# Per-slot completion semaphores for the layer 0 row scatter, with matching waits on the vector and sync engines

A Trainium2 kernel in raw Bass, reviewed for correctness before it was run.

## The reference

~~~python
import numpy as np
import jax
import jax.numpy as jnp
def _softmax(x, axis=-1):
    return jax.nn.softmax(x, axis=axis)
def _gelu(x):
    return jax.nn.gelu(x, approximate=True)
def _silu(x):
    return jax.nn.silu(x)
def _sigmoid(x):
    return jax.nn.sigmoid(x)
def _layernorm(x, axis=-1, eps=1e-05):
    m = jnp.mean(x, axis=axis, keepdims=True)
    v = jnp.var(x, axis=axis, keepdims=True)
    return (x - m) / jnp.sqrt(v + eps)
def _scatter_add(tgt, idx, src, axis=0):
    return tgt.at[idx].add(src)
def _segment_sum(src, seg, n):
    return jax.ops.segment_sum(src, seg, n)
kernel_name = 'mk_flamingo_gated_d2_seqx_r8_ba69bd'
def setup_inputs(seed: int=0):
    np.random.seed(seed)
    _w = jnp.asarray
    def _rec_inputs():
        import jax
        import jax.numpy as jnp
        _rk = jax.random.key(seed)
        x = -0.0002928 + 1 * jax.random.normal(jax.random.fold_in(_rk, 1), (128, 64, 128), jnp.float32)
        _lenS = 64 - jax.random.randint(jax.random.fold_in(_rk, 7), (128,), 0, max(1, 64 // 4) + 1, jnp.int32)
        _lenS2 = 64 - jax.random.randint(jax.random.fold_in(_rk, 8), (128,), 0, max(1, 64 // 4) + 1, jnp.int32)
        _ctx_1024P = jax.random.normal(jax.random.fold_in(_rk, 11), (128, 16, 128), jnp.float32)
        _ctx_1024c = jax.random.dirichlet(jax.random.fold_in(_rk, 511), 0.3 * jnp.ones((16,), jnp.float32), (128, 64))
        _ctx_1024t = jnp.einsum('bsk,bkd->bsd', _ctx_1024c, _ctx_1024P)
        _ctx_1024t = _ctx_1024t * jax.lax.rsqrt(jnp.mean(jnp.square(_ctx_1024t)) + 1e-12) * 0.953939
        ctx_1024 = -1.39393e-06 + 0.999914 * (_ctx_1024t + 0.3 * jax.random.normal(jax.random.fold_in(_rk, 611), (128, 64, 128), jnp.float32))
        _validS = jnp.arange(64)[None, :] < _lenS[:, None]
        _validS2 = jnp.arange(64)[None, :] < _lenS2[:, None]
        _causal = jnp.tril(jnp.ones((64, 64), dtype=bool))
        mask_Bx1x1xS2_if1 = jnp.where(jnp.ones((128, 1, 1, 64), dtype=bool), 1, 0).astype(jnp.int32)
        _g = jax.random.normal(jax.random.fold_in(_rk, 9001), (2, 2), jnp.float32)
        _g = jnp.sign(_g) * jnp.maximum(jnp.abs(_g), 1.0) + (_g == 0) * 1.0
        g_xattn = _g[0]
        g_ffn = _g[1]
        return (x, ctx_1024, mask_Bx1x1xS2_if1, g_xattn, g_ffn)
    x, ctx_1024, mask_Bx1x1xS2_if1, g_xattn, g_ffn = _rec_inputs()
    def _L0_xattn_setup():
        import jax, jax.numpy as jnp
        import numpy as np
        D_MODEL = 128
        N_HEADS = 16
        D_K = D_MODEL // N_HEADS
        WINDOW = 128
        NEG = -1000000000.0
        key = jax.random.key(seed)
        ks = jax.random.split(key, 11)
        B, S = (2, 256)
        scale = 1.0 / np.sqrt(D_MODEL)
        inp = {'Q': jax.random.normal(ks[0], (B, S, D_MODEL), jnp.float32), 'K': jax.random.normal(ks[1], (B, S, D_MODEL), jnp.float32), 'V': jax.random.normal(ks[2], (B, S, D_MODEL), jnp.float32), 'Wq': jax.random.normal(ks[3], (D_MODEL, D_MODEL), jnp.float32) * scale, 'bq': jnp.zeros((D_MODEL,), jnp.float32), 'Wk': jax.random.normal(ks[4], (D_MODEL, D_MODEL), jnp.float32) * scale, 'bk': jnp.zeros((D_MODEL,), jnp.float32), 'Wv': jax.random.normal(ks[5], (D_MODEL, D_MODEL), jnp.float32) * scale, 'bv': jnp.zeros((D_MODEL,), jnp.float32), 'Wo': jax.random.normal(ks[6], (D_MODEL, D_MODEL), jnp.float32) * scale, 'bo': jnp.zeros((D_MODEL,), jnp.float32)}
        return inp
    _L0_xattn_all = _L0_xattn_setup()
    _L0_xattn_in = {k: v for k, v in _L0_xattn_all.items() if k in ('Wq', 'bq', 'Wk', 'bk', 'Wv', 'bv', 'Wo', 'bo')}
    del _L0_xattn_all
    def _L0_ffn_setup():
        import jax, jax.numpy as jnp
        import numpy as np
        B, S, D, F, E, K = (4, 256, 128, 512, 8, 2)
        key = jax.random.key(seed)
        ks = jax.random.split(key, 6)
        std = 0.02
        x = jax.random.normal(ks[0], (B, S, D), dtype=jnp.float32)
        router_w = jax.random.normal(ks[1], (E, D), dtype=jnp.float32) * std
        W1 = jax.random.normal(ks[2], (E, D, F), dtype=jnp.float32) * std
        b1 = jnp.zeros((E, F), dtype=jnp.float32)
        W2 = jax.random.normal(ks[3], (E, F, D), dtype=jnp.float32) * std
        b2 = jnp.zeros((E, D), dtype=jnp.float32)
        return {'x': x, 'router_w': router_w, 'W1': W1, 'b1': b1, 'W2': W2, 'b2': b2}
    _L0_ffn_all = _L0_ffn_setup()
    _L0_ffn_in = {k: v for k, v in _L0_ffn_all.items() if k in ('router_w', 'W1', 'b1', 'W2', 'b2')}
    del _L0_ffn_all
    def _L1_xattn_setup():
        import jax, jax.numpy as jnp
        import numpy as np
        EMBED = 128
        HEADS = 16
        HEAD_DIM = EMBED // HEADS
        B, S = (4, 256)
        key = jax.random.key(seed)
        ks = jax.random.split(key, 8)
        values = jax.random.normal(ks[0], (B, S, EMBED), dtype=jnp.float32)
        keys_in = jax.random.normal(ks[1], (B, S, EMBED), dtype=jnp.float32)
        query = jax.random.normal(ks[2], (B, S, EMBED), dtype=jnp.float32)
        mask = jnp.ones((B, 1, 1, S), dtype=jnp.int32)
        sc = 1.0 / np.sqrt(HEAD_DIM)
        Wv = jax.random.normal(ks[3], (HEAD_DIM, HEAD_DIM), dtype=jnp.float32) * sc
        Wk = jax.random.normal(ks[4], (HEAD_DIM, HEAD_DIM), dtype=jnp.float32) * sc
        Wq = jax.random.normal(ks[5], (HEAD_DIM, HEAD_DIM), dtype=jnp.float32) * sc
        Wo = jax.random.normal(ks[6], (EMBED, EMBED), dtype=jnp.float32) * (1.0 / np.sqrt(EMBED))
        bo = jnp.zeros((EMBED,), dtype=jnp.float32)
        return {'values': values, 'keys': keys_in, 'query': query, 'mask': mask, 'Wv': Wv, 'Wk': Wk, 'Wq': Wq, 'Wo': Wo, 'bo': bo}
    _L1_xattn_all = _L1_xattn_setup()
    _L1_xattn_in = {k: v for k, v in _L1_xattn_all.items() if k in ('Wv', 'Wk', 'Wq', 'Wo', 'bo')}
    del _L1_xattn_all
    def _L1_ffn_setup():
        import jax, jax.numpy as jnp
        import numpy as np
        D_MODEL = 128
        E = 4
        MIN_E = 1
        TH_LO = 0.5
        TH_HI = 2.0
        key = jax.random.key(seed)
        ks = jax.random.split(key, 12)
        B, N, D, H = (4, 256, D_MODEL, 2 * D_MODEL)
        s = 0.02
        return {'x': jax.random.normal(ks[0], (B, N, D), dtype=jnp.float32), 'gate_w': jax.random.normal(ks[1], (D, E), dtype=jnp.float32) * s, 'gate_b': jnp.zeros((E,), dtype=jnp.float32), 'dp_w1': jax.random.normal(ks[2], (D, D // 2), dtype=jnp.float32) * s, 'dp_b1': jnp.zeros((D // 2,), dtype=jnp.float32), 'dp_w2': jax.random.normal(ks[3], (D // 2, 1), dtype=jnp.float32) * s, 'dp_b2': jnp.zeros((1,), dtype=jnp.float32), 'ew1': jax.random.normal(ks[4], (E, D, H), dtype=jnp.float32) * s, 'eb1': jnp.zeros((E, H), dtype=jnp.float32), 'ew2': jax.random.normal(ks[5], (E, H, D), dtype=jnp.float32) * s, 'eb2': jnp.zeros((E, D), dtype=jnp.float32)}
    _L1_ffn_all = _L1_ffn_setup()
    _L1_ffn_in = {k: v for k, v in _L1_ffn_all.items() if k in ('gate_w', 'gate_b', 'dp_w1', 'dp_b1', 'dp_w2', 'dp_b2', 'ew1', 'eb1', 'ew2', 'eb2')}
    del _L1_ffn_all
    return {'x': x, 'ctx_1024': ctx_1024, 'mask_Bx1x1xS2_if1': mask_Bx1x1xS2_if1, 'g_xattn': g_xattn, 'g_ffn': g_ffn, 'L0_xattn_Wq': _L0_xattn_in['Wq'], 'L0_xattn_bq': _L0_xattn_in['bq'], 'L0_xattn_Wk': _L0_xattn_in['Wk'], 'L0_xattn_bk': _L0_xattn_in['bk'], 'L0_xattn_Wv': _L0_xattn_in['Wv'], 'L0_xattn_bv': _L0_xattn_in['bv'], 'L0_xattn_Wo': _L0_xattn_in['Wo'], 'L0_xattn_bo': _L0_xattn_in['bo'], 'L0_ffn_router_w': _L0_ffn_in['router_w'], 'L0_ffn_W1': _L0_ffn_in['W1'], 'L0_ffn_b1': _L0_ffn_in['b1'], 'L0_ffn_W2': _L0_ffn_in['W2'], 'L0_ffn_b2': _L0_ffn_in['b2'], 'L1_xattn_Wv': _L1_xattn_in['Wv'], 'L1_xattn_Wk': _L1_xattn_in['Wk'], 'L1_xattn_Wq': _L1_xattn_in['Wq'], 'L1_xattn_Wo': _L1_xattn_in['Wo'], 'L1_xattn_bo': _L1_xattn_in['bo'], 'L1_ffn_gate_w': _L1_ffn_in['gate_w'], 'L1_ffn_gate_b': _L1_ffn_in['gate_b'], 'L1_ffn_dp_w1': _L1_ffn_in['dp_w1'], 'L1_ffn_dp_b1': _L1_ffn_in['dp_b1'], 'L1_ffn_dp_w2': _L1_ffn_in['dp_w2'], 'L1_ffn_dp_b2': _L1_ffn_in['dp_b2'], 'L1_ffn_ew1': _L1_ffn_in['ew1'], 'L1_ffn_eb1': _L1_ffn_in['eb1'], 'L1_ffn_ew2': _L1_ffn_in['ew2'], 'L1_ffn_eb2': _L1_ffn_in['eb2']}
def reference(x, ctx_1024, mask_Bx1x1xS2_if1, g_xattn, g_ffn, L0_xattn_Wq, L0_xattn_bq, L0_xattn_Wk, L0_xattn_bk, L0_xattn_Wv, L0_xattn_bv, L0_xattn_Wo, L0_xattn_bo, L0_ffn_router_w, L0_ffn_W1, L0_ffn_b1, L0_ffn_W2, L0_ffn_b2, L1_xattn_Wv, L1_xattn_Wk, L1_xattn_Wq, L1_xattn_Wo, L1_xattn_bo, L1_ffn_gate_w, L1_ffn_gate_b, L1_ffn_dp_w1, L1_ffn_dp_b1, L1_ffn_dp_w2, L1_ffn_dp_b2, L1_ffn_ew1, L1_ffn_eb1, L1_ffn_ew2, L1_ffn_eb2):
    import jax
    import jax.numpy as jnp
    def _L0_xattn_ref(Q, K, V, Wq, bq, Wk, bk, Wv, bv, Wo, bo):
        import jax, jax.numpy as jnp
        import numpy as np
        D_MODEL = 128
        N_HEADS = 16
        D_K = D_MODEL // N_HEADS
        WINDOW = 128
        NEG = -1000000000.0
        B, S, _ = Q.shape
        q = Q @ Wq + bq
        k = K @ Wk + bk
        v = V @ Wv + bv
        q = q.reshape(B, S, N_HEADS, D_K).transpose(0, 2, 1, 3)
        k = k.reshape(B, S, N_HEADS, D_K).transpose(0, 2, 1, 3)
        v = v.reshape(B, S, N_HEADS, D_K).transpose(0, 2, 1, 3)
        scores = jnp.einsum('bhqd,bhkd->bhqk', q, k) / jnp.sqrt(jnp.float32(D_K))
        rel = jnp.arange(S)[None, :] - jnp.arange(S)[:, None]
        win = (rel >= -WINDOW) & (rel <= WINDOW)
        scores = jnp.where(win[None, None], scores, NEG)
        probs = jax.nn.softmax(scores, axis=-1)
        out = jnp.einsum('bhqk,bhkd->bhqd', probs, v)
        out = out.transpose(0, 2, 1, 3).reshape(B, S, D_MODEL)
        return out @ Wo + bo
    def _L0_ffn_ref(x, router_w, W1, b1, W2, b2):
        import jax, jax.numpy as jnp
        import numpy as np
        B, S, D, F, E, K = (4, 256, 128, 512, 8, 2)
        logits = jnp.einsum('bsd,ed->bse', x, router_w)
        probs = jax.nn.softmax(logits, axis=-1)
        top_p, top_i = jax.lax.top_k(probs, K)
        top_p = top_p / (jnp.sum(top_p, axis=-1, keepdims=True) + 1e-08)
        out = jnp.zeros_like(x)
        for e in range(E):
            w_e = jnp.sum(jnp.where(top_i == e, top_p, 0.0), axis=-1)
            h = jax.nn.gelu(jnp.einsum('bsd,df->bsf', x, W1[e]) + b1[e])
            y = jnp.einsum('bsf,fd->bsd', h, W2[e]) + b2[e]
            out = out + w_e[..., None] * y
        return out
    def _L1_xattn_ref(values, keys, query, mask, Wv, Wk, Wq, Wo, bo):
        import jax, jax.numpy as jnp
        import numpy as np
        EMBED = 128
        HEADS = 16
        HEAD_DIM = EMBED // HEADS
        B, S = (4, 256)
        n = query.shape[0]
        vl, kl, ql = (values.shape[1], keys.shape[1], query.shape[1])
        h, d = (HEADS, HEAD_DIM)
        v = values.reshape(n, vl, h, d)
        k = keys.reshape(n, kl, h, d)
        q = query.reshape(n, ql, h, d)
        v = jnp.einsum('nlhd,ed->nlhe', v, Wv)
        k = jnp.einsum('nlhd,ed->nlhe', k, Wk)
        q = jnp.einsum('nlhd,ed->nlhe', q, Wq)
        energy = jnp.einsum('nqhd,nkhd->nhqk', q, k)
        energy = jnp.where(mask == 0, jnp.float32(-1e+20), energy)
        attn = jax.nn.softmax(energy / jnp.sqrt(jnp.float32(EMBED)), axis=3)
        out = jnp.einsum('nhql,nlhd->nqhd', attn, v).reshape(n, ql, h * d)
        return out @ Wo.T + bo
    def _L1_ffn_ref(x, gate_w, gate_b, dp_w1, dp_b1, dp_w2, dp_b2, ew1, eb1, ew2, eb2):
        import jax, jax.numpy as jnp
        import numpy as np
        D_MODEL = 128
        E = 4
        MIN_E = 1
        TH_LO = 0.5
        TH_HI = 2.0
        B, N, D = x.shape
        xf = x.reshape(B * N, D)
        T = B * N
        h = jax.nn.relu(xf @ dp_w1 + dp_b1)
        entropy = jax.nn.softplus(h @ dp_w2 + dp_b2)[:, 0]
        norm = jnp.clip((entropy - TH_LO) / (TH_HI - TH_LO), 0.0, 1.0)
        k_tok = jnp.clip(jnp.round(MIN_E + norm * (E - MIN_E)).astype(jnp.int32), MIN_E, E)
        logits = xf @ gate_w + gate_b
        top_logits, top_idx = jax.lax.top_k(logits, E)
        pos = jnp.arange(E)
        sel = pos[None, :] < k_tok[:, None]
        masked = jnp.where(sel, top_logits, -jnp.inf)
        w_top = jax.nn.softmax(masked, axis=-1)
        dense_w = jnp.zeros((T, E), dtype=xf.dtype).at[jnp.arange(T)[:, None], top_idx].set(w_top)
        hid = jax.nn.relu(jnp.einsum('td,edh->teh', xf, ew1) + eb1[None, :, :])
        y = jnp.einsum('teh,ehd->ted', hid, ew2) + eb2[None, :, :]
        out = jnp.einsum('te,ted->td', dense_w, y)
        return out.reshape(B, N, D)
    x = x + jnp.tanh(g_xattn[0]) * _L0_xattn_ref(_layernorm(x, axis=-1), ctx_1024, ctx_1024, L0_xattn_Wq, L0_xattn_bq, L0_xattn_Wk, L0_xattn_bk, L0_xattn_Wv, L0_xattn_bv, L0_xattn_Wo, L0_xattn_bo)
    x = x + jnp.tanh(g_ffn[0]) * _L0_ffn_ref(_layernorm(x, axis=-1), L0_ffn_router_w, L0_ffn_W1, L0_ffn_b1, L0_ffn_W2, L0_ffn_b2)
    x = x + jnp.tanh(g_xattn[1]) * _L1_xattn_ref(ctx_1024, ctx_1024, _layernorm(x, axis=-1), mask_Bx1x1xS2_if1, L1_xattn_Wv, L1_xattn_Wk, L1_xattn_Wq, L1_xattn_Wo, L1_xattn_bo)
    x = x + jnp.tanh(g_ffn[1]) * _L1_ffn_ref(_layernorm(x, axis=-1), L1_ffn_gate_w, L1_ffn_gate_b, L1_ffn_dp_w1, L1_ffn_dp_b1, L1_ffn_dp_w2, L1_ffn_dp_b2, L1_ffn_ew1, L1_ffn_eb1, L1_ffn_ew2, L1_ffn_eb2)
    return x
_drawn_inputs = setup_inputs
def setup_inputs(seed=0):
    import zlib
    import numpy as np
    out = dict(_drawn_inputs(seed))
    spreads = {'g_ffn': (-1.0, 0.6),
     'L0_xattn_bq': (0.0, 0.373),
     'L0_xattn_bk': (0.0, 0.8),
     'L0_xattn_bv': (0.0, 0.1),
     'L0_xattn_bo': (0.0, 0.1),
     'L0_ffn_b1': (0.0, 0.575),
     'L0_ffn_b2': (0.0, 0.1),
     'L1_xattn_bo': (0.0, 0.1),
     'L1_ffn_gate_b': (0.0, 0.1),
     'L1_ffn_dp_b1': (0.0, 0.1),
     'L1_ffn_eb1': (0.0, 0.55),
     'L1_ffn_eb2': (0.0, 0.1)}
    factors = {}
    for name, (base, spread) in spreads.items():
        noise = np.random.default_rng([zlib.crc32(name.encode()), seed]).standard_normal(out[name].shape)
        drawn = base * np.exp(spread * noise) if base else spread * noise
        out[name] = jnp.asarray(drawn.astype(out[name].dtype))
    for name, factor in factors.items():
        out[name] = (out[name] * factor).astype(out[name].dtype)
    return out
~~~

## The kernel before

This version failed with a semaphore race:

~~~text
SemaphoreRace: DVE (I-6257) waits for semaphore $155 scattered >= 64, which can be met by Pool (I-1585) (incremented it to 16), Pool (I-1588) (incremented it to 32), Pool (I-1591) (incremented it to 48), Pool (I-1594) (incremented it to 64) and also by Pool (I-1627) (incremented it to 144), Pool (I-1630) (incremented it to 160), Pool (I-1633) (incremented it to 176), Pool (I-1636) (incremented it to 192): on hardware the wait may pass after either.
~~~

Parts that the change does not touch are left out, as marked.

~~~python
import numpy as np
import concourse.bass as bass
from concourse import mybir
from contextlib import ExitStack
F32 = mybir.dt.float32
F32R = mybir.dt.float32r
BF16 = mybir.dt.bfloat16
I32 = mybir.dt.int32
ALU = mybir.AluOpType
ACT = mybir.ActivationFunctionType
AX = mybir.AxisListType.X
P = 128
B, S, DM = 128, 64, 128
H, DK = 16, 8
TOK = B * S
TILES = TOK // P
GROUPS = TILES // 2
GT = 2 * P
VW = 2 * DK + 2
E0, F0 = 8, 512
FB0 = F0 // P
E1, F1 = 4, 256
FB1 = F1 // P
CH = 512
HD1 = DM // 2
ET = 256
NT = 2 * TOK // ET + E0
RE = TOK + ET
EPS = 1e-5
BIG = 3e38
NEG = -1e20
SCALES = (DK ** -0.5, DM ** -0.5)
ROUND = 12582912.0
C_ID, C_TRI, C_IND = 0, 128, 256
C_BLK = 384
C_DESC = C_BLK + 4
C_BASE = C_DESC + E0
C_ROW = C_BASE + E0
C_THR = C_ROW + NT
C_TIE = C_THR + TOK // ET
C_ALL = C_TIE + E1 * E1
# ... lines 42 to 55 left out
def at(u, k, mult=1, add=0, per=2):
    if isinstance(u, int):
        return mult * (per * u + k) + add
    return u * (per * mult) + (mult * k + add)
SETUP, LATE = 16 * 8, 16 * 12
STEPS = 8
LOOP0, LOOP1 = 12, 28
MAIN = GROUPS - STEPS
RB = 4
TAIL = {25: 29, 27: 31, 29: 33, 31: 34}
LAST_ROWS = {29: (20,), 30: (21, 22), 31: (23, 24), 32: (25, 26), 33: (27,), 34: (28, 29), 35: (30, 31)}
BLOCKS = MAIN // RB + len(TAIL)
def carry(touch, value):
    if not isinstance(value, int):
        touch()
class Group:
    def __init__(self, u, k, layer):
        self.u, self.k, self.layer, self.par = u, k, layer, k % 2
    def plus(self, d):
        return Group(self.u, self.k + d, self.layer)
    def real(self):
        return not isinstance(self.u, int) or 0 <= self.k < GROUPS
    def at(self, mult=1, add=0):
        return at(self.u, self.k, mult, add, STEPS)
    def count(self, mult=1, add=0):
        return at(self.u, self.k, mult, add + mult * GROUPS * self.layer, STEPS)
    def half_count(self):
        return self.u * (8 * STEPS) + 16 * (self.k // 2 + 1 + GROUPS // 2 * self.layer)
    def in_main(self):
        return not isinstance(self.u, int) or self.k < MAIN
    def ends_block(self):
        return self.k % RB == RB - 1 if self.in_main() else self.k % 2 == 1
    def block(self, add=0):
        if self.in_main():
            return self.u * (STEPS // RB) + (self.k // RB + add)
        return MAIN // RB + (self.k - MAIN) // 2 + add
    def block_tiles(self):
        if self.in_main():
            return 2 * RB, self.u * (2 * STEPS) + 2 * RB * (self.k // RB)
        return 4, 2 * (self.k - 1)
def ln_step(g):
    return at(g.u, g.k, 1, 3 + g.layer * (GROUPS + 4), STEPS)
def wait(eng, sem, value):
    if not isinstance(value, int) or value > 0:
        eng.wait_ge(sem, value)
def build(nc, A, out):
    with ExitStack() as ctx:
        def sb(name, shape, dt=F32):
            return ctx.enter_context(nc.sbuf_tensor(name, shape, dt))
        def sem(name):
            return ctx.enter_context(nc.semaphore(name))
        ps_s = ctx.enter_context(nc.psum_tensor("ps_s", [P, 4, 512], F32))
        ps_p = ctx.enter_context(nc.psum_tensor("ps_p", [P, 2, 512], F32))
        ps_m = ctx.enter_context(nc.psum_tensor("ps_m", [P, 2, 512], F32))
        x = sb("x", [P, TILES, DM])
        xn3T = sb("xn3T", [P, TOK])
        cst = sb("cst", [P, C_ALL])
        tri = sb("tri", [P, P], BF16)
        ones = sb("ones", [P, P], BF16)
        ind = sb("ind", [2, P], BF16)
        negm = sb("negm", [2, TILES, S], BF16)
        wq = [sb(f"wq{i}", [P, DM]) for i in range(2)]
        wk = [sb(f"wk{i}", [P, DM]) for i in range(2)]
# ... lines 119 to 146 left out
        PT = [sb(f"PT{i}", [P, 512]) for i in range(4)]
        rden = sb("rden", [P, 2, 8, 2])
        On = [sb(f"On{i}", [P, 2, DM]) for i in range(2)]
        OT = [sb(f"OT{i}", [P, GT]) for i in range(2)]
# ... lines 151 to 154 left out
        mhalf, eps4, spare, spare_v = sb("mhalf", [P, 4]), sb("eps4", [P, 4]), sb("spare", [1, 5]), sb("spare_v", [1, 4])
        lgb = sb("lgb", [P, 2 * RB, E0])
        m1 = sb("m1", [P, 2 * RB])
        dlt = sb("dlt", [P, 2 * RB, E0])
        cand = sb("cand", [P, 2 * RB, E0])
        top = sb("top", [P, 2 * RB])
# ... lines 161 to 183 left out
        jump = sb("jump", [P, E0])
        moved = Pr[1][:, 0, 0:2 * TILES].rearrange("p (s n) -> p s n", s=2)
        cge = Pr[0][:, 2, 0:E0 * TOK // ET].rearrange("p (e n) -> p e n", e=E0)
        tge, tjump = (Pr[0][0:1, i, 0:NT * (E0 - 1)].rearrange("p (n e) -> p n e", e=E0 - 1) for i in range(2))
# ... lines 188 to 204 left out
        EX = 2 * F0 + 2 * FB0 * ET
# ... lines 206 to 209 left out
        b2a = late(EX, E0 * DM)
        d_all = late(EX + E0 * DM, TILES * E0).rearrange("p (t e) -> p t e", e=E0)
        xn2r = late(0, 2 * STEPS * DM).rearrange("p (s t d) -> p s t d", s=STEPS, t=2)
        assert 2 * STEPS * DM + TILES * S <= EX and EX + E0 * DM + TILES * E0 <= TOK
        maskn = late(2 * STEPS * DM, TILES * S)[0:2, :].bitcast(I32).rearrange("b (t k) -> b t k", t=TILES)
        b1s = [sb(f"b1s{i}", [P, FB0]) for i in range(4)]
        ysb = [w1a[:, 2 * GT * i:2 * GT * (i + 1)].rearrange("p (s t d) -> p s t d", s=2, t=2) for i in range(2)]
        gi = [sb(f"gi{i}", [P, 4], I32) for i in range(2)]
        t1 = sb("t1", [P, 2, HD1])
        t2 = sb("t2", [P, 2, HD1])
        z_all = sb("z_all", [P, TILES])
        gl = sb("gl", [P, TILES, E1])
        big = [Pr[i][:, 0:2, :].rearrange("p a (t e f) -> p (a t) e f", e=E1, f=E1) for i in range(2)]
        sel = Pr[0][:, 2, 0:TILES * E1].rearrange("p (t e) -> p t e", e=E1)
        we = sb("we", [P, TILES, E1])
        ent, ent2, gmx, kt = (sb(n, [P, TILES]) for n in ("ent", "ent2", "gmx", "kt"))
        hD = [Kbd[i][:, :, :, :].rearrange("p a b k -> p (a b k)").rearrange("p (f t) -> p f t", f=FB1)
              for i in range(2)]
        lists = nc.dram_tensor("lists", [E0 * RE, DM], F32, kind="Internal").ap()
        louts = nc.dram_tensor("louts", [NT * ET, DM], F32, kind="Internal").ap()
# ... lines 230 to 233 left out
        bank6, bank7 = ps_m[:, 0, :], ps_m[:, 1, :]
        lg_bank, kq_bank, rk_bank, v_bank = (ps_s[:, i, :] for i in range(4))
        setup_in, late_in, x_in0, x_in1, experts_in = (sem(n) for n in (
            "setup_in", "late_in", "x_in0", "x_in1", "experts_in"))
        ctx_in = [sem("ctx_in0"), sem("ctx_in1")]
        kbd_in = [sem("kbd_in0"), sem("kbd_in1")]
        folded_done, folded_ready = sem("folded_done"), sem("folded_ready")
        tanh_done, consts_done, wo_scaled, bv_done, orow_done = (sem(n) for n in (
            "tanh_done", "consts_done", "wo_scaled", "bv_done", "orow_done"))
        lnq_st, lnq_mv, xn_ready = (sem(n) for n in ("lnq_st", "lnq_mv", "xn_ready"))
        lnf_st, lnf_mv, xn2_ready = (sem(n) for n in ("lnf_st", "lnf_mv", "xn2_ready"))
        ln_ve, ln_rs = sem("ln_ve"), sem("ln_rs")
        xt_done, kq_done, v_done, s_done, pt_done, pv_done = (sem(n) for n in (
            "xt_done", "kq_done", "v_done", "s_done", "pt_done", "pv_done"))
        ot_done, out_done, xt2_done, lg_done, rk_done = (sem(n) for n in (
            "ot_done", "out_done", "xt2_done", "lg_done", "rk_done"))
        xnT_ready, kq_ready, v_ready = (sem(n) for n in ("xnT_ready", "kq_ready", "v_ready"))
        max_done, sub_done, exp_done, pt_ready = (sem(n) for n in ("max_done", "sub_done", "exp_done", "pt_ready"))
        rec_done, on_ready, ot_ready, xc_ready, x1_ready = (sem(n) for n in (
            "rec_done", "on_ready", "ot_ready", "xc_ready", "x1_ready"))
        xn2T_ready, lg_read, gate_step = (sem(n) for n in ("xn2T_ready", "lg_read", "gate_step"))
        route, hot_ready, rank_read, seen_ready, pos_ready, scattered = (sem(n) for n in (
            "route", "hot_ready", "rank_read", "seen_ready", "pos_ready", "scattered"))
        place2, place_ready, move_step = sem("place2"), sem("place_ready"), sem("move_step")
        cnt_done, cnti_ready, plan_step, plan_ready, zeros_in = (sem(n) for n in (
            "cnt_done", "cnti_ready", "plan_step", "plan_ready", "zeros_in"))
        dexp_done, w_step, w_ready = (sem(n) for n in ("dexp_done", "w_step", "w_ready"))
        rows_in = [sem(f"rows_in{i}") for i in range(4)]
        rows_out = [sem("rows_out0"), sem("rows_out1")]
        w1_ready, w2_ready, xinT_ready, yo_ready = (sem(n) for n in ("w1_ready", "w2_ready", "xinT_ready", "yo_ready"))
        b2_ready = sem("b2_ready")
        et_done, h_done, gelu_done, y_done = (sem(n) for n in ("et_done", "h_done", "gelu_done", "y_done"))
        gathered = [sem("gathered0"), sem("gathered1")]
        gi_ready, comb_step, comb_done = (sem(n) for n in ("gi_ready", "comb_step", "comb_done"))
        ent_step, ent_act, gates_step, gates_act, gates_ready = (sem(n) for n in (
            "ent_step", "ent_act", "gates_step", "gates_act", "gates_ready"))
        xinTh_ready, w1l_ready = sem("xinTh_ready"), sem("w1l_ready")
        v_in = sem("v_in")
        v1_split, x_split = sem("v1_split"), sem("x_split")
        h1_done, relu_done, y1_done, acc_b, acc_y, out_st = (sem(n) for n in (
            "h1_done", "relu_done", "y1_done", "acc_b", "acc_y", "out_st"))
        drained = {
            "OT": (ot_ready, 1, 1), "OUT": (x1_ready, 1, 1), "O0": (on_ready, 2, 1), "O1": (on_ready, 2, 2),
            "XT": (xnT_ready, 1, 1),
# ... lines 278 to 284 left out
        def bank_free(pe, bank, g, name):
            names = jobs(bank, g)
            i = [n for n, _ in names].index(name)
            before = names[:i]
            for back in range(1, 4):
                before = before or jobs(bank, g.plus(-back))
            if not before:
                return
            last, m = before[-1]
            s_, mult, add = drained[last]
            pe.wait_ge(s_, m.count(mult, add))
        def scores_read(pe, g, q):
            pe.wait_ge(sub_done, (g if g.real() else Group(0, GROUPS - 1, g.layer)).count(4, q + 1))
        def steps(eng, layer, step):
            for s in range(-4, LOOP0):
                step(Group(0, s, layer))
            with eng.Fori(0, (LOOP1 - LOOP0) // STEPS) as u:
                for k in range(STEPS):
                    step(Group(u, LOOP0 + k, layer))
            for s in range(LOOP1, GROUPS + 4):
                step(Group(0, s, layer))
        def router_due(g, off, tail_off):
            b = g.plus(off)
            if b.real() and b.in_main() and b.ends_block():
                return b
            if isinstance(g.u, int):
                for end, at_step in TAIL.items():
                    if tail_off is not None and g.k == at_step + tail_off:
                        return Group(0, end, g.layer)
            return None
        def sl(t, n=1):
            return slice(t, t + n) if isinstance(t, int) else bass.ds(t, n)
        block = ctx.enter_context(nc.Block())
        @block.sync
        def _(sp):
            def load_ctx(g):
                wait(sp, v_done, g.count(1, -1))
                tokens = sl(g.at(2 * GT), 2 * GT)
                sp.dma_start(ctxg[g.par][:, :, :, :].rearrange("p b i k -> p (b i k)"),
                             A["ctxT"][:, tokens]).then_inc(ctx_in[g.par], 16)
                if g.layer == 1:
                    sp.wait_ge(s_done, g.count(4, -4))
                    for h in range(H):
                        rows = slice(DK * h, DK * h + DK)
                        sp.dma_start(Kbd[g.par][rows, :, h % 4, :],
                                     A["ctxT"][rows, tokens].rearrange("p (b i k) -> p b i k", b=4, i=2)[:, :, 0, :]
                                     ).then_inc(kbd_in[g.par], 16)
            xv = A["x"].rearrange("(t p) d -> p t d", p=P)
            sp.dma_start(x[:, 0:8, :], xv[:, 0:8, :]).then_inc(x_in0, 16)
            for dst, src in ((cst[:, :], A["consts"]), (gates[:, :], A["gates"].partition_broadcast(P)),
                             (wo[0][:, :], A["L0_xattn_Wo"]), (bcol[:, :], A["bcol"]),
                             (bo[0][:, :], A["L0_xattn_bo"].partition_broadcast(P)), (wk[0][:, :], A["L0_xattn_Wk"]),
                             (wq[0][:, :], A["L0_xattn_Wq"]), (wv[0][:, :], A["L0_xattn_Wv"])):
                sp.dma_start(dst, src).then_inc(setup_in, 16)
            for par in range(2):
                load_ctx(Group(0, par, 0))
            sp.dma_start(x[:, 8:TILES, :], xv[:, 8:TILES, :]).then_inc(x_in1, 16)
            for dst, src in ((wr0[:, :], A["wr0"]), (maskn, A["mask"].rearrange("(t b) k -> b t k", b=2)),
                             (bo[1][:, :], A["L1_xattn_bo"].partition_broadcast(P)), (wo[1][:, :], A["wo1"]),
# ... lines 344 to 348 left out
                             (db2[:, :], A["L1_ffn_dp_b2"].partition_broadcast(P))):
                sp.dma_start(dst, src).then_inc(late_in, 16)
            def step(g):
                if g.plus(2).real() and (g.layer or not isinstance(g.u, int) or g.k >= 0):
                    load_ctx(g.plus(2))
                if g.layer == 0 and isinstance(g.u, int) and g.k == 0:
                    for dst, src in ((w1a[:, :].rearrange("p (e f) -> p e f", e=E0), A["L0_ffn_W1"].rearrange("e d f -> d e f")),
                                     (w2a[:, :].rearrange("p (e f d) -> p (e f) d", e=E0, f=FB0),
                                      A["L0_ffn_W2"].rearrange("e (f p) d -> p (e f) d", p=P)),
                                     (b1a[:, :], A["b1a"]),
                                     (b2a, A["b2a"].partition_broadcast(P)),
                                     (c1[:, :], A["c1"]),
                                     (c2[:, :, :].rearrange("p e d -> p (e d)"), A["c2"].partition_broadcast(P))):
                        sp.dma_start(dst, src).then_inc(experts_in, 16)
            steps(sp, 0, step)
            sp.wait_ge(cnti_ready, 1)
            for e in range(E0):
                n = sp.value_load(cnti[0:1, e:e + 1], min_val=0, max_val=TOK)
                sp.dma_start(lists[bass.ds(n + e * RE, ET), :].rearrange("(p b) d -> p (b d)", p=P),
                             zero[:, :]).then_inc(zeros_in, 16)
            sp.wait_ge(zeros_in, 16 * E0)
            sp.wait_ge(plan_ready, 1)
            sp.wait_ge(scattered, 16 * 2 * TILES)
            def load_rows(u, k):
                wait(sp, et_done, at(u, k, 1, -3, 4))
                r = sp.value_load(tri_row[0:1, sl(at(u, k, per=4))], min_val=0, max_val=E0 * RE - ET)
                sp.dma_start(xin[k % 4], lists[bass.ds(r, ET), :].rearrange("(t p) d -> p t d", p=P)).then_inc(
                    rows_in[k % 4], 16)
            for k in range(4):
                load_rows(0, k)
            with sp.Fori(1, NT // 4) as u:
                for k in range(4):
                    load_rows(u, k)
            sp.wait_ge(yo_ready, NT)
            for dst, src in ((v1.rearrange("p (e f) -> p e f", e=E1), A["L1_ffn_ew1"].rearrange("e d f -> d e f")),
                             (v2.rearrange("p (e f d) -> p (e f) d", e=E1, f=FB1),
                              A["L1_ffn_ew2"].rearrange("e (f p) d -> p (e f) d", p=P))):
                sp.dma_start(dst, src).then_inc(v_in, 16)
            steps(sp, 1, step)
            ov = out.rearrange("(t p) d -> p t d", p=P)
            def store_out(c):
                sp.wait_ge(acc_y, c * (4 * E1) + 4 * E1)
                sp.dma_start(ov[:, sl(c * 4, 4), :], x[:, sl(c * 4, 4), :]).then_inc(out_st, 16)
            with sp.Fori(0, TILES // 4) as c:
                store_out(c)
            sp.wait_ge(out_st, 16 * (TILES // 4))
        @block.gpsimd
        def _(pool):
# ... lines 397 to 406 left out
            def rows_plus_constant(g):
                if g.layer == 0:
                    if isinstance(g.u, int) and g.k == 4:
                        pool.wait_ge(x_in1, 16)
                else:
                    pool.wait_ge(comb_done, g.at(2, 2))
                wait(pool, x1_ready, g.count(1, -1))
                nc.gpsimd.tensor_tensor(xc[g.par][:, :, :], x[:, sl(g.at(2), 2), :],
                                        orow[g.layer][:, :].unsqueeze(1).to_broadcast([P, 2, DM]),
                                        ALU.add).then_inc(xc_ready, 1)
            def scatter(g):
                pool.wait_ge(pos_ready, g.block(1))
                pool.wait_ge(xn2_ready, g.count(2, 2))
                carry(lambda: touch(g.par), g.at())
                for slot in range(2):
                    for t in range(2):
                        if g.in_main():
                            i = 2 * (g.k % RB) + t
                            where = pos[:, slot, i:i + 1]
                        else:
                            i = 2 * g.par + t
                            where = pos_end[:, (g.k - MAIN) // 2, slot, i:i + 1]
                        nc.gpsimd.indirect_dma_start(lists, bass.IndirectOffsetOnAxis(ap=where, axis=0),
                                                     xn2r[:, g.k % STEPS, t, :], None).then_inc(scattered, 16)
            def gather(g):
                i = g.par
                wait(pool, comb_done, g.at(2, -2))
                carry(lambda: touch(2), g.at())
                nc.gpsimd.tensor_copy(gi[i][:, :].rearrange("p (s t) -> p s t", s=2),
                                      place[:, :, sl(g.at(2), 2)]).then_inc(gi_ready, 1)
                pool.wait_ge(gi_ready, g.at(1, 1))
                carry(lambda: touch(3), g.at())
                for s_ in range(2):
                    for t in range(2):
                        c = 2 * s_ + t
                        nc.gpsimd.indirect_dma_start(ysb[i][:, s_, t, :], None, louts,
                                                     bass.IndirectOffsetOnAxis(ap=gi[i][:, c:c + 1], axis=0)
                                                     ).then_inc(gathered[i], 16)
            def step(g):
                def have(d):
                    return g.plus(d).real()
                if g.layer == 0:
                    if isinstance(g.u, int) and g.k in LAST_ROWS:
                        for k in LAST_ROWS[g.k]:
                            scatter(Group(0, k, 0))
                    elif have(-9):
                        scatter(g.plus(-9))
                if have(-1):
                    rows_plus_constant(g.plus(-1))
                if have(-2) or have(2):
                    inverse_deviations(g)
                if g.layer == 1 and have(4):
# ... lines 459 to 498 left out
            split(v1, v1h, v1l, v1_split, 1)
            pool.wait_ge(xn2T_ready, 2 * GROUPS)
            def split_chunk(u, k):
                if not isinstance(u, int):
# ... lines 503 to 511 left out
        def _(act):
            def copy(dst, src, bias=None):
                if bias is None:
                    return nc.scalar.activation(dst, src, ACT.Copy)
# ... lines 516 to 633 left out
            for k in range(E1):
                relu(0, k)
            with act.Fori(1, TILES // 4) as u:
                for k in range(E1):
                    relu(u, k)
        @block.vector
        def _(dve):
            V = nc.vector
            def touch(i):
                V.memset(spare_v[:, i:i + 1], 0.0)
            def flat(ap):
                return ap.rearrange("p a d -> p (a d)")
            def statistics(g, slot, s_st):
                carry(lambda: touch(slot), g.at())
                for j in range(2):
                    V.bn_stats(st[:, slot + j, :], flat(x[:, sl(g.at(2, j)), :])).then_inc(s_st, 1)
            def moments(g, slot, s_st, s_mv, s_out):
                dve.wait_ge(s_st, g.count(2, 2))
                wait(dve, s_out, g.count(2, 0))
                carry(lambda: touch(slot + 1), g.at())
                for j in range(2):
                    V.bn_aggr(mv[:, slot + j, :], st[:, slot + j, :]).then_inc(s_mv, 1)
            def normalise(g, slot, dst, step_, s_out):
                dve.wait_ge(ln_rs, ln_step(step_))
                for j in range(2):
                    V.tensor_scalar(dst[:, j, :], flat(x[:, sl(g.at(2, j)), :]), mv[:, slot + j, 0:1],
                                    rs[:, slot + j:slot + j + 1], ALU.subtract, ALU.mult).then_inc(s_out, 1)
            def statistics_in(g):
                if g.layer == 0:
                    if isinstance(g.u, int) and g.k in (0, 4):
                        dve.wait_ge(x_in0 if g.k == 0 else x_in1, 16)
                else:
                    dve.wait_ge(comb_done, g.at(2, 2))
                wait(dve, lnq_mv, g.count(2, 0))
                statistics(g, 2, lnq_st)
            def normalise_in(g, step_):
                wait(dve, xt_done, g.count(1, -1))
                normalise(g, 2, xn[g.par], step_, xn_ready)
            def statistics_mid(g):
                dve.wait_ge(x1_ready, g.count(1, 1))
                wait(dve, lnf_mv, g.count(2, 0))
                statistics(g, 0, lnf_st)
            def normalise_mid(g, step_):
                if g.layer == 0:
                    if not isinstance(g.u, int) or g.k >= STEPS:
                        wait(dve, scattered, g.at(64, 64 - 64 * STEPS))
                    normalise(g, 0, xn2r[:, g.k % STEPS, :, :], step_, xn2_ready)
                else:
                    wait(dve, xt2_done, g.count(1, -1))
                    normalise(g, 0, xn2[g.par], step_, xn2_ready)
            def residual(g):
                dve.wait_ge(out_done, g.count(1, 1))
                dve.wait_ge(xc_ready, g.count(1, 1))
                V.tensor_tensor(x[:, sl(g.at(2), 2), :], bank6[:, 0:GT].rearrange("p (t d) -> p t d", t=2),
                                xc[g.par][:, :, :], ALU.add).then_inc(x1_ready, 1)
            def per_key(ap):
                return ap.rearrange("p (h k) -> p h k", k=S)
            def maximum(g, q):
                dve.wait_ge(s_done, g.count(4, q + 1))
                V.tensor_reduce(mx[g.par][:, q, :], per_key(ps_s[:, q, :]), AX, ALU.max).then_inc(max_done, 1)
            def subtract(g, q):
                dve.wait_ge(max_done, g.count(4, q + 1))
                wait(dve, pv_done, g.count(4, -4))
                V.tensor_tensor(per_key(Pr[g.par][:, q, :]), per_key(ps_s[:, q, :]),
                                mx[g.par][:, q, :].unsqueeze(2).to_broadcast([P, 8, S]),
                                ALU.subtract).then_inc(sub_done, 1)
            def heads_view(pr):
# ... lines 701 to 711 left out
            def router_logits(g):
                dve.wait_ge(lg_done, g.count(1, 1))
                i = 2 * (g.k % RB) if g.in_main() else 2 * g.par
                V.tensor_copy(lgb[:, i:i + 2, :],
                              lg_bank[:, 0:2 * E0].rearrange("p (t e) -> p t e", t=2)).then_inc(lg_read, 1)
            ROUTE = 15
# ... lines 718 to 728 left out
            def first_choice(g):
                link = chain(route, g.block(0) * ROUTE)
                m, tile0 = g.block_tiles()
                dve.wait_ge(lg_read, g.count(1, 1))
# ... lines 733 to 735 left out
                link(V.tensor_reduce(top[:, 0:m], cand[:, 0:m, :], AX, ALU.max))
                V.tensor_tensor(hot[:, 0, 0:m, :], ranked(m), per_tile(top, m), ALU.is_equal).then_inc(route, 1)
                V.tensor_copy(d_all[:, sl(tile0, m), :], dlt[:, 0:m, :])
            def second_choice(g):
                link = chain(route, g.block(0) * ROUTE + 5)
                m, tile0 = g.block_tiles()
                dve.wait_ge(route, g.block(0) * ROUTE + 5)
                link(V.scalar_tensor_tensor(dl2[:, 0:m, :], hot[:, 0, 0:m, :], -BIG, dlt[:, 0:m, :], ALU.mult, ALU.add))
                link(V.tensor_reduce(m2[:, 0:m], dl2[:, 0:m, :], AX, ALU.max))
                link(V.tensor_tensor(cand[:, 0:m, :], dl2[:, 0:m, :], per_tile(m2, m), ALU.is_equal))
                link(V.tensor_tensor(cand[:, 0:m, :], cand[:, 0:m, :], ranked(m), ALU.mult))
                V.tensor_reduce(top[:, 0:m], cand[:, 0:m, :], AX, ALU.max).then_inc(route, 1)
                V.tensor_copy(m2_all[:, sl(tile0, m)], m2[:, 0:m]).then_inc(place2, 1)
            def both_choices(g):
                link = chain(route, g.block(0) * ROUTE + 10)
                m, _ = g.block_tiles()
                dve.wait_ge(route, g.block(0) * ROUTE + 10)
                link(V.tensor_tensor(hot[:, 1, 0:m, :], ranked(m), per_tile(top, m), ALU.is_equal))
                V.tensor_tensor(hotb[:, 0:m, :], hot[:, 0, 0:m, :], hot[:, 1, 0:m, :], ALU.add).then_inc(hot_ready, 1)
                V.tensor_reduce(hsum[:, :], hot[:, :, 0:m, :].rearrange("p s t e -> p e s t"),
                                mybir.AxisListType.XY, ALU.add).then_inc(route, 1)
            def route_places(g):
                m, tile0 = g.block_tiles()
                dve.wait_ge(rk_done, g.block(1))
                V.tensor_tensor(rank[:, 0:m, :], rk_bank[:, 0:m * E0].rearrange("p (t e) -> p t e", t=m),
                                base.unsqueeze(1).to_broadcast([P, m, E0]), ALU.add).then_inc(rank_read, 1)
                dve.wait_ge(route, g.block(0) * ROUTE + 12)
                V.tensor_tensor(seen[:, :], seen[:, :], hsum[:, :], ALU.add).then_inc(route, 1)
                dve.wait_ge(rank_read, g.block(1))
                V.tensor_tensor(rsel[:, :, 0:m, :], hot[:, :, 0:m, :],
                                rank[:, 0:m, :].unsqueeze(1).to_broadcast([P, 2, m, E0]), ALU.mult).then_inc(route, 1)
                dve.wait_ge(route, g.block(0) * ROUTE + 14)
                V.tensor_copy(seenb[:, :], seen[:, :]).then_inc(seen_ready, 1)
                V.tensor_reduce(posf[:, :, 0:m], rsel[:, :, 0:m, :], AX, ALU.add).then_inc(route, 1)
                dve.wait_ge(route, g.block(0) * ROUTE + 15)
                if g.in_main():
                    wait(dve, scattered, g.at(64, -64 * (RB - 1)))
                    V.tensor_copy(pos[:, :, :], posf[:, :, :]).then_inc(pos_ready, 1)
                else:
                    V.tensor_copy(pos_end[:, (g.k - MAIN) // 2, :, :], posf[:, :, 0:m]).then_inc(pos_ready, 1)
                V.tensor_copy(pos_all[:, :, sl(tile0, m)], posf[:, :, 0:m])
            def gate_logits(g):
                lg = lg_bank[:, 0:2 * (E1 + HD1)].rearrange("p (t e) -> p t e", t=2)
                dve.wait_ge(lg_done, g.count(1, 1))
                V.tensor_tensor(gl[:, sl(g.at(2), 2), :], lg[:, :, 0:E1],
                                gb1[:, :].unsqueeze(1).to_broadcast([P, 2, E1]), ALU.add)
                V.tensor_tensor(t1[:, :, :], lg[:, :, E1:], db1[:, :].unsqueeze(1).to_broadcast([P, 2, HD1]),
                                ALU.add).then_inc(lg_read, 1)
            def gate_hidden(g):
                dve.wait_ge(lg_read, g.count(1, 1))
                V.scalar_tensor_tensor(t2[:, :, :], t1[:, :, :], 0.0, dw2[:, :].unsqueeze(1).to_broadcast([P, 2, HD1]),
                                       ALU.max, ALU.mult).then_inc(gate_step, 1)
            def gate_depth(g):
                dve.wait_ge(gate_step, g.at(2, 1))
                V.tensor_reduce(z_all[:, sl(g.at(2), 2)], t2[:, :, :], AX, ALU.add).then_inc(gate_step, 1)
            def combine(g):
                dve.wait_ge(gathered[g.par], g.u * (32 * STEPS) + 64 * (g.k // 2 + 1))
                for s_ in range(2):
                    for t in range(2):
# ... lines 795 to 799 left out
            def step(g):
# ... lines 801 to 805 left out
                if g.layer == 0:
                    if isinstance(g.u, int) and g.k == 3:
                        layer1_constants()
                    block = router_due(g, -6, 1)
# ... lines 810 to 817 left out
                    now(residual, -2)
                    block = router_due(g, -5, None)
                    if block:
                        both_choices(block)
# ... lines 822 to 830 left out
                    now(denominators, -1, 0)
                    block = router_due(g, -4, None)
                    if block:
                        second_choice(block)
                    block = router_due(g, -3, 0)
                    if block:
                        first_choice(block)
                        if not block.in_main():
                            second_choice(block)
                            both_choices(block)
# ... lines 841 to 867 left out
            def layer1_constants():
                dve.wait_ge(late_in, LATE)
                V.tensor_scalar(negm[:, :, :], maskn, 0, NEG, ALU.is_equal, ALU.mult)
                V.tensor_scalar(wo[1][:, :], wo[1][:, :], tg[:, 1:2], None, ALU.mult).then_inc(wo_scaled, 1)
                V.tensor_scalar(orow[1][:, :], bo[1][:, :], tg[:, 1:2], None, ALU.mult).then_inc(orow_done, 1)
            for i in range(2):
                V.memset(Vbd[i][:, :, :, :], 0.0)
# ... lines 875 to 891 left out
            dve.wait_ge(tanh_done, 1)
            V.tensor_scalar(wo[0][:, :], wo[0][:, :], tg[:, 0:1], None, ALU.mult).then_inc(wo_scaled, 1)
            dve.wait_ge(bv_done, 1)
            V.scalar_tensor_tensor(orow[0][:, :], bo[0][:, :], tg[:, 0:1], bank6[:, 0:DM],
# ... lines 896 to 981 left out
            link = chain(ent_step, 0)
            dve.wait_ge(gate_step, 2 * GROUPS)
            link(V.tensor_scalar(ent[:, :], z_all[:, :], db2[:, 0:1], None, ALU.add))
            link(V.scalar_tensor_tensor(ent2[:, :], ent[:, :], -1.0, ent[:, :], ALU.mult, ALU.max))
# ... lines 986 to 1011 left out
            link(V.tensor_tensor(we[:, :, :], we[:, :, :], be(gmx[:, :]), ALU.mult))
            V.tensor_scalar(we[:, :, :], we[:, :, :], tg[:, 3:4], None, ALU.mult).then_inc(gates_ready, 1)
            dve.wait_ge(gates_ready, 1)
            def add_expert(u, e):
# ... lines 1016 to 1030 left out
        def _(pe):
# ... lines 1032 to 1038 left out
            def scores(g, half):
                if half == 0:
# ... lines 1041 to 1043 left out
                    if g.layer == 1:
                        pe.wait_ge(kbd_in[g.par], g.u * (8 * H * STEPS) + 16 * H * (g.k // 2 + 1))
                else:
                    ranks_before = router_due(g, -6, 1) if g.layer == 0 else None
                    if ranks_before:
                        pe.wait_ge(rank_read, ranks_before.block(1))
                    pe.wait_ge(v_ready, g.count(1, 1))
                pair = (2 * half, 2 * half + 1)
# ... lines 1052 to 1131 left out
            def ranks(g, step_):
                m, _ = g.block_tiles()
                scores_read(pe, step_, 2)
                pe.wait_ge(hot_ready, g.block(1))
                wait(pe, seen_ready, g.block(0))
                o = rk_bank[:, 0:m * E0].rearrange("p (t e) -> p t e", t=m)
                mm(o, tri[:, :], hotb[:, 0:m, :], start=True, stop=False, skip_group_check=True)
# ... lines 1139 to 1185 left out
            steps(pe, 0, step)
            pe.wait_ge(seen_ready, BLOCKS)
            mm(bank6[:, 0:E0], ones[:, :], seenb[:, :], start=True, stop=True).then_inc(cnt_done, 1)
            def rows_turned(u, k):
# ... lines 1190 to 1226 left out
            pe.wait_ge(cnti_ready, 1)
            pe.wait_ge(xn2T_ready, GROUPS)
            for k in range(-1, 4):
                tile_step(0, k)
# ... lines 1231 to 1251 left out
            def rows1(u, k):
# ... lines 1253 to 1260 left out
                ins.then_inc(y1_done, 1)
            pe.wait_ge(xn2T_ready, 2 * GROUPS)
            pe.wait_ge(gate_step, 2 * GROUPS)
            pe.wait_ge(v1_split, 2)
            pe.wait_ge(v_in, 16 * 2)
# ... lines 1266 to 1277 left out
def kernel(**inputs):
# ... lines 1279 to 1308 left out
    ins = {n: nc.dram_tensor(f"in_{n}", v.shape, mybir.dt.from_np(v.dtype), kind="ExternalInput").ap()
           for n, v in arrays.items()}
    out = nc.dram_tensor("out", (TOK, DM), F32, kind="ExternalOutput").ap()
# ... lines 1312 to 1315 left out
~~~

## The change

The scatter of normalised rows into `lists` used one semaphore for every group, although several groups' indirect DMAs are in flight at once. The change gives each of the eight `xn2r` ring slots its own semaphore, so that a count on it belongs to one group's four DMAs. `slot_count` turns a group into the count its slot must reach. The slot reuse in `normalise_mid` and the `pos` reuse in `route_places` are rewritten to use it, and the final wait on the sync queue becomes a wait for `64 * GROUPS // STEPS` on each of the eight semaphores.

~~~diff
--- before.py
+++ after.py
@@ -84,8 +84,10 @@
     def in_main(self):
         return not isinstance(self.u, int) or self.k < MAIN
     def ends_block(self):
         return self.k % RB == RB - 1 if self.in_main() else self.k % 2 == 1
+    def slot_count(self, back=0):
+        return self.u * 64 + 64 * (self.k // STEPS + 1 - back)
     def block(self, add=0):
         if self.in_main():
             return self.u * (STEPS // RB) + (self.k // RB + add)
         return MAIN // RB + (self.k - MAIN) // 2 + add
@@ -251,10 +253,11 @@
         max_done, sub_done, exp_done, pt_ready = (sem(n) for n in ("max_done", "sub_done", "exp_done", "pt_ready"))
         rec_done, on_ready, ot_ready, xc_ready, x1_ready = (sem(n) for n in (
             "rec_done", "on_ready", "ot_ready", "xc_ready", "x1_ready"))
         xn2T_ready, lg_read, gate_step = (sem(n) for n in ("xn2T_ready", "lg_read", "gate_step"))
-        route, hot_ready, rank_read, seen_ready, pos_ready, scattered = (sem(n) for n in (
-            "route", "hot_ready", "rank_read", "seen_ready", "pos_ready", "scattered"))
+        route, hot_ready, rank_read, seen_ready, pos_ready = (sem(n) for n in (
+            "route", "hot_ready", "rank_read", "seen_ready", "pos_ready"))
+        scattered = [sem(f"scattered{i}") for i in range(STEPS)]
         place2, place_ready, move_step = sem("place2"), sem("place_ready"), sem("move_step")
         cnt_done, cnti_ready, plan_step, plan_ready, zeros_in = (sem(n) for n in (
             "cnt_done", "cnti_ready", "plan_step", "plan_ready", "zeros_in"))
         dexp_done, w_step, w_ready = (sem(n) for n in ("dexp_done", "w_step", "w_ready"))
@@ -367,9 +370,10 @@
                 sp.dma_start(lists[bass.ds(n + e * RE, ET), :].rearrange("(p b) d -> p (b d)", p=P),
                              zero[:, :]).then_inc(zeros_in, 16)
             sp.wait_ge(zeros_in, 16 * E0)
             sp.wait_ge(plan_ready, 1)
-            sp.wait_ge(scattered, 16 * 2 * TILES)
+            for slot in scattered:
+                sp.wait_ge(slot, 64 * GROUPS // STEPS)
             def load_rows(u, k):
                 wait(sp, et_done, at(u, k, 1, -3, 4))
                 r = sp.value_load(tri_row[0:1, sl(at(u, k, per=4))], min_val=0, max_val=E0 * RE - ET)
                 sp.dma_start(xin[k % 4], lists[bass.ds(r, ET), :].rearrange("(t p) d -> p t d", p=P)).then_inc(
@@ -426,9 +430,9 @@
                         else:
                             i = 2 * g.par + t
                             where = pos_end[:, (g.k - MAIN) // 2, slot, i:i + 1]
                         nc.gpsimd.indirect_dma_start(lists, bass.IndirectOffsetOnAxis(ap=where, axis=0),
-                                                     xn2r[:, g.k % STEPS, t, :], None).then_inc(scattered, 16)
+                                                     xn2r[:, g.k % STEPS, t, :], None).then_inc(scattered[g.k % STEPS], 16)
             def gather(g):
                 i = g.par
                 wait(pool, comb_done, g.at(2, -2))
                 carry(lambda: touch(2), g.at())
@@ -674,10 +678,9 @@
                 wait(dve, lnf_mv, g.count(2, 0))
                 statistics(g, 0, lnf_st)
             def normalise_mid(g, step_):
                 if g.layer == 0:
-                    if not isinstance(g.u, int) or g.k >= STEPS:
-                        wait(dve, scattered, g.at(64, 64 - 64 * STEPS))
+                    wait(dve, scattered[g.k % STEPS], g.slot_count(1))
                     normalise(g, 0, xn2r[:, g.k % STEPS, :, :], step_, xn2_ready)
                 else:
                     wait(dve, xt2_done, g.count(1, -1))
                     normalise(g, 0, xn2[g.par], step_, xn2_ready)
@@ -768,9 +771,12 @@
                 V.tensor_copy(seenb[:, :], seen[:, :]).then_inc(seen_ready, 1)
                 V.tensor_reduce(posf[:, :, 0:m], rsel[:, :, 0:m, :], AX, ALU.add).then_inc(route, 1)
                 dve.wait_ge(route, g.block(0) * ROUTE + 15)
                 if g.in_main():
-                    wait(dve, scattered, g.at(64, -64 * (RB - 1)))
+                    for back in range(RB, 2 * RB):
+                        if not isinstance(g.u, int) or g.k >= back:
+                            m_ = g.plus(-back)
+                            dve.wait_ge(scattered[m_.k % STEPS], m_.slot_count())
                     V.tensor_copy(pos[:, :, :], posf[:, :, :]).then_inc(pos_ready, 1)
                 else:
                     V.tensor_copy(pos_end[:, (g.k - MAIN) // 2, :, :], posf[:, :, 0:m]).then_inc(pos_ready, 1)
                 V.tensor_copy(pos_all[:, :, sl(tile0, m)], posf[:, :, 0:m])
~~~

## The check

The check is the build for the chip, then a run in the instruction-level simulator with its race detector on. The run must end, and the outputs must be finite and agree with the reference within bounds. The ways it can end:

A. it passes
B. a data race: two accesses to the same memory (SBUF, PSUM or DRAM) that nothing orders, a PSUM bank conflict among them
C. a semaphore race: a wait that different increments can meet, or an increment or clear that is not ordered with a wait and can change what the wait sees
D. deadlock or hang: instructions wait on each other for ever, whether the build finds the cycle, the simulator stops, or the run times out
E. NaN or inf turns up in an output or on the way
F. wrong values: finite, but they differ from the reference by more than the check allows
G. a read of memory that was never written or still holds another tile's data, or an access out of bounds
H. the build refuses the kernel: no space, an operand or instruction that the hardware rules do not allow, or a check of the builder such as low-precision accumulation
I. the chip stops the program with an error

## The review, before the run

**Semaphore identity.** The old wait was ambiguous because DMAs of several groups counted on one semaphore and DMAs may finish in any order. `scattered[g.k % STEPS]` now gets 4 × 16 = 64 per group. Inside `Fori` the group index is 8u + k, so its slot is k % 8 on every trip. `slot_count()` is 64·(u + k//8 + 1), the exact count after that group.

**Two groups on one slot.** Groups i and i+8 share a semaphore. `scatter(i+8)` waits `xn2_ready`, which follows `normalise_mid(i+8)`. That function first waits `scattered[g.k % STEPS], g.slot_count(1)`, which is 64·(i//8), group i−8's count when read for group i. The second group's increments therefore cannot start before the first group's 64 have arrived. All waits are for full multiples of 64, so the four DMAs of one group need no order among themselves.

**xn2r reuse.** The writer is `normalise_mid(i)` on DVE and one reader is the scatter of i−8. For i < 8 the value is the integer 0, and `wait` drops it. Group 8 waits 64 on slot 0. Group 31 waits 192 on slot 7, which group 23 supplies. The old wait covered all groups up to i−8; the older ones were already awaited by earlier `normalise_mid` calls in DVE order.

**pos reuse.** `pos` holds one block of four groups. For a block ending at e, the previous users are e−7 to e−4, which is `range(RB, 2 * RB)`.
- e = 3: no waits are emitted.
- e = 7: groups 0–3, 64 each.
- e = 23: groups 16–19, slots 0–3, 192 each.

In the loop the guard is always true. Should k−back go negative, Python's floor division and modulo still give the right slot and count. Groups e+1 to e+4 on these slots need a later `pos_ready`, so they cannot overshoot the wait. Tail blocks write separate `pos_end` columns and need no wait.

**Totals.** Steps 9–28 scatter groups 0–19, and `LAST_ROWS` covers 20–31 once each. Each slot receives four groups, or 256. The sync wait is `64 * GROUPS // STEPS` = 256 on all eight, so reads of `lists` and reuse of the `xn2r` area by the expert phase stay behind the scatter.

**Deadlock.** `route_places(e)` runs at DVE step e+6 and needs Pool scatters of steps e+2 to e+5. For e = 23, group 19 goes at Pool step 28 and DVE asks at step 29. In the tail, blocks 25, 27, 29 and 31 are placed at steps 30, 32, 34 and 35. Their first scatters are at 31, 32, 34 and 35, and DVE handles placement near the start of a step. The new waits depend on the same last groups as the old ones, so no new cycle appears.

**Resources.** The visible declarations come to about 110 semaphores. The old `scattered` was the 56th and was numbered 155, so numbering starts near 100 and ends near 209, below 256. The register-valued waits are of the form u·64 + c with few distinct c, fewer than before.

**Other DMA semaphores.** `gathered`, `ctx_in`, `kbd_in` and `rows_in` are each split by buffer, and each reuse waits on a consumer. For `kbd_in`, 16 DMAs × 16 × 4 groups per trip is 1024, matching `8 * H * STEPS`. `zeros_in` is awaited in full.

**Zero fill against scatter.** The zero DMAs start at row n of each expert list, and the scatter fills rows below n. They are issued before the scatter wait, but the addresses are disjoint.

**Numerics and shapes.** No arithmetic, dtype or layout changes.

**Least trust.** The old run failed at DVE's first wait on `scattered`, so its result says little about what follows. The expert phase and layer 1 are partly not shown. A partial wait on `experts_in` or `late_in`, or a leftover use of `scattered` as a single semaphore there, cannot be excluded.

Chances: A 0.74, B 0.06, C 0.08, D 0.04, E 0.01, F 0.03, G 0.01, H 0.02, I 0.01.

Forecast: A

## The result

The version failed with a data race.

~~~text
RaceCondition: Single-core race (core 0)
READ(lgb) without proper synchronization with prior op WRITE(lgb) which is DVE instruction #981, but this READ is only synchronized with DVE instructions through #979.
Prior Instruction I-7493 : DVE TensorCopy wait:S[lg_done]>=27 out=[dt.float32@lgb_set:[[64, 128], [1, 16]]] in=[dt.float32@ps_s_set:[[2048, 128], [1, 16]]]  update:S[lg_read]++1
Current Instruction I-7509 : DVE TensorReduce wait:S[lg_read]>=26 out=[dt.float32@m1_set:[[8, 128], [1, 4]]] in=[dt.float32@lgb_set:[[64, 128], [8, 4], [1, 8]]] op=AluOpType.max axis=AxisListType.X  update:S[route]++1
~~~

## The repair

A later version passed the same check. Against the failing version:

~~~diff
--- before.py
+++ after.py
@@ -708,39 +708,40 @@
                 V.reciprocal(rden[:, pr, :, :], heads_view(pr)[:, :, 2 * DK:VW]).then_inc(rec_done, 1)
             def heads(g, pr):
                 dve.wait_ge(rec_done, g.count(2, pr + 1))
                 wait(dve, ot_done, g.count(1, -1))
                 V.tensor_tensor(On[g.par][:, pr, :].rearrange("p (j h d) -> p j h d", j=8, h=2),
                                 heads_view(pr)[:, :, 0:2 * DK].rearrange("p j (h d) -> p j h d", h=2),
                                 rden[:, pr, :, :].unsqueeze(3).to_broadcast([P, 8, 2, DK]), ALU.mult).then_inc(on_ready, 1)
             def router_logits(g):
                 dve.wait_ge(lg_done, g.count(1, 1))
-                i = 2 * (g.k % RB) if g.in_main() else 2 * g.par
+                i = 2 * (g.k % RB)
                 V.tensor_copy(lgb[:, i:i + 2, :],
                               lg_bank[:, 0:2 * E0].rearrange("p (t e) -> p t e", t=2)).then_inc(lg_read, 1)
             ROUTE = 15
             def chain(sem_, start):
                 n = [0]
                 def link(ins):
                     n[0] += 1
                     ins.then_inc(sem_, 1)
                     dve.wait_ge(sem_, start + n[0])
                 return link
             def ranked(m):
                 return desc.unsqueeze(1).to_broadcast([P, m, E0])
             def per_tile(ap, m):
                 return ap[:, 0:m].unsqueeze(2).to_broadcast([P, m, E0])
             def first_choice(g):
                 link = chain(route, g.block(0) * ROUTE)
                 m, tile0 = g.block_tiles()
+                lg = lgb[:, 0:m, :] if g.in_main() else lgb[:, 2 * ((g.k - 1) % RB):2 * ((g.k - 1) % RB) + m, :]
                 dve.wait_ge(lg_read, g.count(1, 1))
-                link(V.tensor_reduce(m1[:, 0:m], lgb[:, 0:m, :], AX, ALU.max))
-                link(V.tensor_tensor(dlt[:, 0:m, :], lgb[:, 0:m, :], per_tile(m1, m), ALU.subtract))
+                link(V.tensor_reduce(m1[:, 0:m], lg, AX, ALU.max))
+                link(V.tensor_tensor(dlt[:, 0:m, :], lg, per_tile(m1, m), ALU.subtract))
                 link(V.scalar_tensor_tensor(cand[:, 0:m, :], dlt[:, 0:m, :], 0.0, ranked(m), ALU.is_equal, ALU.mult))
                 link(V.tensor_reduce(top[:, 0:m], cand[:, 0:m, :], AX, ALU.max))
                 V.tensor_tensor(hot[:, 0, 0:m, :], ranked(m), per_tile(top, m), ALU.is_equal).then_inc(route, 1)
                 V.tensor_copy(d_all[:, sl(tile0, m), :], dlt[:, 0:m, :])
             def second_choice(g):
                 link = chain(route, g.block(0) * ROUTE + 5)
                 m, tile0 = g.block_tiles()
                 dve.wait_ge(route, g.block(0) * ROUTE + 5)
                 link(V.scalar_tensor_tensor(dl2[:, 0:m, :], hot[:, 0, 0:m, :], -BIG, dlt[:, 0:m, :], ALU.mult, ALU.add))
~~~

## Which parts matter

Each of these was run through the same check:

- only the part of the repair at lines 717 to 717 (from `i = 2 * (g.k % RB) if g.in_main() else 2 * g.par`) of the failing version: failed with a data race, as before
- only the part of the repair at lines 735 to 737 (from `dve.wait_ge(lg_read, g.count(1, 1))`) of the failing version: failed with a data race, as before

## Why

The fault is in the layer 0 router, in lines the change does not touch. `lgb` holds eight tile slots. In the main part, `router_logits` places group g at `2 * (g.k % RB)`, so four groups occupy all eight slots. In the tail it uses `2 * g.par`, so every pair of groups shares slots 0 to 3. Only two groups fit, and the third overwrites the first.

The constants give TILES = 64, GROUPS = 32 and MAIN = 24, so the tail is groups 24 to 31.

- Group 24 writes `lgb[:, 0:2, :]`.
- Group 25 writes `lgb[:, 2:4, :]`.
- Group 26 writes `lgb[:, 0:2, :]` again.

`first_choice` for the block ending at 25 reads `lgb[:, 0:m, :]` with m = 4, so slots 0 to 3. It must run before group 26's copy, but it does not. `TAIL = {25: 29, 27: 31, 29: 33, 31: 34}` runs it at step 29, which is four steps after group 25. A main block runs at its last group plus three, through `router_due(g, -3, 0)`.

The tool message shows the resulting order. The copy waits `lg_done>=27`, which is `g.count(1, 1)` for group 26. The reduction waits `lg_read>=26`, which is group 25, and its input is `[8, 4], [1, 8]`, four tiles. The copy is the prior instruction on DVE. Its own increment takes `lg_read` to 27, so a wait for 26 does not cover it. That is the reported race.

The missing order is only the symptom. A wait for 27 would order the two instructions, yet block 25 would then take group 26's logits as those of group 24, whose logits are gone. Both `hot` and `d_all` would be wrong for tiles 48 and 49 (not run).

The repair has two halves. `i = 2 * (g.k % RB)` places groups 24 to 31 at slots 0, 2, 4, 6, 0, 2, 4, 6. The new `lg` view reads slots 0:4 for blocks 25 and 29, and 4:8 for blocks 27 and 31. Group 26 now writes 4:6 while block 25 reads 0:4. The wait stays as it was, so the repair removes the overlap itself and cures the fault.

The runs of the parts show that both halves are needed.

- With only the read side changed, block 25 still reads 0:4 and group 26 still writes 0:2, so the same conflict remains.
- With only the write side changed, block 25 has the same slots as in the passing version, so its conflict is gone and another must remain. By the same arithmetic it is block 27, which still reads 0:4 at step 31 after group 28 has written 0:2. That run's message is not shown, so this place is counted out, not read off.

The two changed reads, `m1` and `dlt`, belong together because both take `lg`. The printed repair contains nothing unrelated. It also leaves the per-slot `scattered` waits as they are, and that version passes, so they are not part of the failure.

The evidence does not settle what DVE instruction #979 is, nor where exactly `router_logits` is called, since that line is left out. The values the failing version would have produced were not compared.

## On a chip

It would do harm on a chip: DVE issues group 26's copy before block 25's read, so group 24's logits are overwritten and its tokens are routed and weighted from another group's logits. This rests on the code and on the instruction order in the tool message, and it was not run on a chip. The Trainium skill's page "VectorE: DVE Perf Modes" adds that consecutive Vector instructions with no semaphore between them can read stale data, but the overwrite does not depend on that.

## The review in hindsight

The review followed the changed semaphore and checked the buffers tied to it, `xn2r` and `pos`. It worked out that tail "blocks 25, 27, 29 and 31 are placed at steps 30, 32, 34 and 35", but used those steps only to look for deadlock. The same table was never applied to `lgb`, whose writer was printed, as was the wait on `lg_read` in `first_choice`.

The printed code was enough to expect it. A main block's `first_choice` runs at its last group plus three and waits on `lg_read`, which DVE itself increments. Unless the tail changes the lag, `router_logits` therefore runs at most three steps after its group and ahead of `first_choice`. Group 26's copy then falls at or before step 29, where `TAIL` runs `first_choice` for block 25, and `2 * g.par` puts it on group 24's slots.

"The old run failed at DVE's first wait on `scattered`, so its result says little about what follows" was right. It then sent suspicion to "The expert phase and layer 1", while the use of `lgb` in the tail of the layer 0 router, equally untested, went unexamined.

The analysis of the per-slot semaphores holds: they stay unchanged in the passing version.

## What to carry to other kernels

When a fix removes the first failure a run reported, the later code is still unproven, so check the untouched buffers there as well. For a buffer indexed modulo a group count, compare the number of groups it holds with the lag between writer and reader, separately for the main part and the tail. If a later group lands on a slot before the earlier one is read, a longer wait in the reader orders the two but the data is still lost. Let the groups use more slots (here the buffer already had them), change the writer's index and the reader's slice together, and check again that each reuse of a slot is ordered after its last read.
